# A change to a kernel

A Trainium2 kernel in raw Bass. Each change is traced through the code before it is run; then its result is given, and at the end why.

## The inputs

From the reference program:

~~~python
kernel_name = 'mk_conv_attn_hybrid_d2_conv_nchw128_r2_aab419'
~~~

The reference program's inputs, by name, type and shape:

~~~text
x: float32 [4, 64, 32, 32]
L0_conv_W_in_f: float32 [64, 256]
L0_conv_conv_w_f: float32 [128, 2]
L0_conv_conv_b_f: float32 [128]
L0_conv_W_x_f: float32 [128, 40]
L0_conv_W_dt_f: float32 [8, 128]
L0_conv_b_dt_f: float32 [128]
L0_conv_A_log_f: float32 [128, 16]
L0_conv_D_f: float32 [128]
L0_conv_W_out_f: float32 [128, 64]
L0_conv_W_in_b: float32 [64, 256]
L0_conv_conv_w_b: float32 [128, 2]
L0_conv_conv_b_b: float32 [128]
L0_conv_W_x_b: float32 [128, 40]
L0_conv_W_dt_b: float32 [8, 128]
L0_conv_b_dt_b: float32 [128]
L0_conv_A_log_b: float32 [128, 16]
L0_conv_D_b: float32 [128]
L0_conv_W_out_b: float32 [128, 64]
L0_conv_gn_gamma: float32 [64]
L0_conv_gn_beta: float32 [64]
L1_attn_Wq: float32 [64, 64]
L1_attn_Wk: float32 [64, 64]
L1_attn_Wv: float32 [64, 64]
L1_ffn_sigma: float32 [16]
L1_ffn_phi: float32 [2048, 16]
L1_ffn_M_u: float32 [4, 3, 64, 64]
L1_ffn_M_phi_plus: float32 [4, 16, 64, 64]
L1_ffn_M_phi_minus: float32 [4, 16, 64, 64]
L1_ffn_log_weights: float32 [4]
L1_ffn_gumbel: float32 [4]
~~~

## The kernel

This version passes the check below. Parts that the changes do not touch are left out, as marked.

~~~python
from contextlib import ExitStack
import concourse.bass as bass
from concourse import mybir
F32 = mybir.dt.float32
BF16 = mybir.dt.bfloat16
F32R = mybir.dt.float32r
ALU = mybir.AluOpType
ACT = mybir.ActivationFunctionType
AX = mybir.AxisListType
B = 4
C = 64
L = 1024
H = 512
D = 128
N = 16
R = 8
# ... lines 17 to 19 left out
DIRS = "fb"
DEEP = 4
PAIR = 4
DECAYS = 3
Y_LAG = 3
TILES = L // 128
SPANS = TILES // 2
SPAN = 2 * 128
EXPERTS = 4
# ... lines 29 to 36 left out
PARTS = 3
BC = 2 * N
DT_ROW = PARTS * BC
# ... lines 40 to 48 stand in the diff
        return
    engine.wait_ge(semaphore, count)
class Shared:
    pass
def attention_tensors(nc, ctx):
    def sb(name, shape, dt=F32):
        return ctx.enter_context(nc.sbuf_tensor(name, shape, dt))
    a = Shared()
    a.ident = sb("ident", [128, 128])
# ... lines 58 to 74 left out
def norm_tensors(nc, ctx):
    def sb(name, shape, dt=F32):
        return ctx.enter_context(nc.sbuf_tensor(name, shape, dt))
    g = Shared()
    g.cols = sb("gn_cols", [C, 2])
    g.both = sb("mixed_and_low", [128, L])
    g.mixed = g.both[0:C, :]
# ... lines 82 to 91 left out
def norm_squares(nc, act, g, b, junk, data):
    act.wait_ge(g.mixed_ready, b + 1)
    nc.scalar.activation(junk, data, ACT.Square, scale=GN_COUNT ** -0.5,
                         accum_out=g.sums[:, 1:2]).then_inc(g.squared_ready, 1)
# ... lines 96 to 115 left out
def norm_scale(nc, dve, g, b):
# ... lines 117 to 123 left out
    nc.vector.tensor_scalar(gn[:, 5:6], gn[:, 6:7], g.cols[:, 1:2], None, ALU.add).then_inc(g.ready, 1)
def norm_silu(nc, act, g, b):
    act.wait_ge(g.ready, b + 1)
    nc.scalar.activation(g.mixed[:, :], g.mixed[:, :], ACT.Silu, scale=g.gn[:, 4:5],
                         bias=g.gn[:, 5:6]).then_inc(g.act_ready, 1)
TOKEN_NORM = 5
def center_tokens(nc, dve, semaphore, count, v, cen, sq, small, lo=0, hi=TILES):
    v, cen, sq, small = v[:, lo:hi, :], cen[:, lo:hi, :], sq[:, lo:hi, :], small[:, :, lo:hi]
    def chain(step, instruction):
        instruction.then_inc(semaphore, 1)
        dve.wait_ge(semaphore, count + step)
# ... lines 135 to 139 left out
    nc.vector.tensor_scalar(small[:, 1, :], small[:, 1, :], 1.0 / C, LN_EPS, ALU.mult, ALU.add).then_inc(semaphore, 1)
def mamba_stage(nc, ins, a, g, e, x1):
    with ExitStack() as ctx:
        def sb(name, shape, dt=F32):
            return ctx.enter_context(nc.sbuf_tensor(name, shape, dt))
        def sem(name):
            return ctx.enter_context(nc.semaphore(name))
        x_pair = sb("x_pair", [2 * C, B, L + 1])
        x_flat = x_pair.rearrange("c b t -> c (b t)")
        packed_in = [sb(f"packed_in_{d}", [2 * C, 3, D]) for d in DIRS]
        w_in, taps, w_gate = ([p[:, j, :] for p in packed_in] for j in range(3))
        w_conv = [sb(f"w_conv_{d}", [2 * C, D]) for d in DIRS]
        packed_inner = [sb(f"packed_inner_{d}", [D, DT_ROW + R + C + N + 2]) for d in DIRS]
        w_x = [p[:, 0:DT_ROW + R] for p in packed_inner]
        w_out = [p[:, DT_ROW + R:DT_ROW + R + C] for p in packed_inner]
        a_log = [p[:, DT_ROW + R + C:DT_ROW + R + C + N] for p in packed_inner]
        cols = [p[:, DT_ROW + R + C + N:] for p in packed_inner]
# ... lines 157 to 163 stand in the diff
        bc_rows = nc.dram_tensor("bc_rows", (2, 2 * N, L), F32, kind="Internal").ap()
# ... lines 165 to 173 stand in the diff
        hidden = [sb(f"hidden_{i}", [D, L]) for i in range(DEEP)]
        b_wide = [sb(f"b_wide_{i}", [D, L]) for i in range(BC_DEEP)]
        c_wide = [sb(f"c_wide_{i}", [D, L]) for i in range(BC_DEEP)]
        drive = [sb(f"drive_{i}", [D, L]) for i in range(2)]
        prod = [sb(f"prod_{i}", [D, L]) for i in range(PAIR)]
        mixed = g.mixed
        xn_t = z_raw[0:C, :]
        cen, sq = (soft[:, j * H:(j + 1) * H].rearrange("p (i c) -> p i c", c=C) for j in range(2))
        xn = a.late[:, H:2 * H].rearrange("p (i c) -> p i c", c=C)
        ps_x = ctx.enter_context(nc.psum_tensor("ps_x", [128, L], F32))
        ps_d = ctx.enter_context(nc.psum_tensor("ps_d", [128, L], F32))
        ps_y = ctx.enter_context(nc.psum_tensor("ps_y", [128, L], F32))
        ps_w = ctx.enter_context(nc.psum_tensor("ps_w", [128, L], F32))
        names = """weights_in x_in z_taken consts w_conv_ready a_ready bc_out
# ... lines 188 to 200 stand in the diff
         ) = [sem(name) for name in names.split()]
        first_in = [sem(f"first_in_{d}") for d in DIRS]
        b_in = [sem(f"b_in_{i}") for i in range(BC_DEEP)]
        c_in = [sem(f"c_in_{i}") for i in range(BC_DEEP)]
        FIRST = 16 * 3, 16
        WEIGHTS = 16 * (2 * 3 + 1)
# ... lines 207 to 219 stand in the diff
            return own_states(last).index(s) % DECAYS
        def decay_freed(u, s, last=False):
            at = own_states(last).index(s) - DECAYS
            if at >= 0:
                return N * u + own_states(last)[at] + 1
            return N * (u - 1) + [p for p in own_states(False) if decay_slot(p) == at + DECAYS][-1] + 1
        def halves(t):
            return [t[:, h * H:(h + 1) * H] for h in range(L // H)]
        with nc.Block() as block:
            @block.sync
            def _(sp):
# ... lines 231 to 236 left out
                for i, d in enumerate(DIRS):
# ... lines 238 to 240 left out
                    sp.dma_start(w_dt[i][DT_ROW:DT_ROW + R, :], ins[f"W_dt_{d}"]).then_inc(weights_in, 16)
                    sp.dma_start(w_dt[i][DT_ROW + R:DT_ROW + R + 1, :], ins[f"b_dt_{d}"]).then_inc(weights_in, 16)
                sp.dma_start(g.cols[:, :], ins["gn_cols"]).then_inc(weights_in, 16)
# ... lines 244 to 254 left out
                def store_rows(u, i):
                    sp.wait_ge(dt_low_ready, u + 1)
                    at_least(sp, prod_ready, N * (u - 1))
                    sp.dma_start(bc_rows[i], dt_low[BC_ROW:BC_ROW + 2 * N, :]).then_inc(bc_out, 16)
                def drive_done(u, s):
                    if s in shared(u == 2 * B - 1):
# ... lines 261 to 279 stand in the diff
                        if s == 12 and u < 2 * B - 1:
                            store_rows(u + 1, 1 - i)
# ... lines 282 to 291 left out
            def _(pool):
                zeros = [x_pair[C:, :, 0:1], x_pair[0:C, :, L:], ident[:, :]]
                for i, part in enumerate(zeros):
                    nc.gpsimd.memset(part, 0.0).then_inc(consts, 1)
                    pool.wait_ge(consts, i + 1)
                nc.gpsimd.memset(dt_low[DT_ROW:, :], 1.0).then_inc(consts, 1)
# ... lines 298 to 303 left out
                for i, (part, value) in enumerate(((a.mask[:, :, :, :], 0.0), (a.mask_t[:, :, :, :], 0.0),
                                                   (e.quarter[:, :], 0.25))):
                    nc.gpsimd.memset(part, value).then_inc(a.zeros, 1)
# ... lines 307 to 320 left out
                nc.gpsimd.tensor_tensor(e.sigma4[:, :], e.sigma[:, :], e.quarter[:, :], ALU.pow).then_inc(e.softmax_ready, 1)
                def residual(b):
# ... lines 323 to 332 stand in the diff
                        for s in range(N):
                            n, k = u * N + s, i * N + s
                            pool.wait_ge(hidden_ready, n + 1)
                            pool.wait_ge(c_in[s % BC_DEEP], 16 * (u * (N // BC_DEEP) + s // BC_DEEP + 1))
                            at_least(pool, prod_summed, n - PAIR + 1)
# ... lines 338 to 346 stand in the diff
                                if i == 1 and s == 8:
                                    residual(b - 1)
# ... lines 349 to 351 left out
                            if i == 1 and last and s == 5:
                                pool.wait_ge(ln_step, TOKEN_NORM)
                                nc.gpsimd.tensor_tensor(a.small[:, 2, :], a.small[:, 1, :], a.minus_half[:, :],
# ... lines 355 to 361 stand in the diff
                batch(B - 1, last=True)
            @block.tensor
            def _(pe):
                def project(i, b, w, done, ps=ps_w):
                    for h, out in enumerate(halves(ps)):
                        mm = nc.tensor.matmul(out, w, x_flat[:, bass.ds(b * (L + 1) + i + h * H, H)], start=True, stop=True)
                    mm.then_inc(done, 1)
# ... lines 369 to 375 stand in the diff
                    scanned(u - 1, WIDE_SHARED[0])
                    project(i, b, w_conv[i][:, :], xp_ready)
# ... lines 378 to 384 stand in the diff
                    for h, out in enumerate(halves(ps_w)):
# ... lines 386 to 416 stand in the diff
                    for h, out in enumerate(halves(ps_y)):
                        for i in range(2):
                            mm = nc.tensor.matmul(out[0:C, :], w_out[i], halves(gated[i])[h],
                                                  start=(i == 0), stop=(i == 1))
                    mm.then_inc(out_ready, 1)
                def batch(b, first=False, last=False):
                    for i in range(2):
                        u = 2 * b + i
                        for s in range(N):
                            n, k = u * N + s, i * N + s
                            v, j, bv = u + 1, 1 - i, (b if i == 0 else b + 1)
                            ahead = not (last and i == 1)
# ... lines 429 to 441 stand in the diff
                                        pe.wait_ge(first_in[1], FIRST[1])
                                        pe.wait_ge(w_conv_ready, 2)
                                    if first and i == 1:
                                        pe.wait_ge(x_in, X_LOADS)
# ... lines 446 to 466 stand in the diff
                                                 x1[:, SPAN * delta + parity:SPAN * (delta + 1):2], ident[0:C, 0:C])
                    mm.then_inc(tok_psum, 1)
                def normed():
                    pe.wait_ge(xn_ready, 1)
                    pe.wait_ge(tok_ready, 1)
                    scanned(2 * B - 1, LAST_SHARE[-1])
                    for t in range(TILES):
                        mm = nc.tensor.transpose(ps_w[0:C, t * 128:(t + 1) * 128], xn[:, t, :], ident[:, :])
# ... lines 475 to 487 left out
                def values():
                    pe.wait_ge(k_ready, 1)
                    for t in range(TILES):
                        mm = nc.tensor.matmul(ps_w[:, t * C:(t + 1) * C], xn_t[:, t * 128:(t + 1) * 128], a.wv[:, :],
# ... lines 492 to 497 left out
                project(0, 0, w_conv[0][:, :], xp_ready)
                pe.wait_ge(weights_in, WEIGHTS)
# ... lines 500 to 508 stand in the diff
                batch(B - 1, last=True)
                for k in range(2 * N - Y_LAG, 2 * N):
                    sum_states(2 * N * (B - 1) + k, k)
# ... lines 512 to 514 left out
            def _(act):
                def take_z(u, i, first=False):
                    act.wait_ge(z_ready, u + 1)
                    if not first:
                        at_least(act, gate_ready, u)
# ... lines 520 to 528 stand in the diff
                    nc.scalar.activation(gate[i][:, :], z_raw[:, :], ACT.Silu).then_inc(gate_ready, 1)
                def norm_take(b):
                    act.wait_ge(out_ready, b + 1)
                    at_least(act, g.x1_ready, b)
                    at_least(act, g.rows_out, 16 * b)
                    nc.scalar.activation(mixed[:, :], ps_y[0:C, :], ACT.Copy, accum_out=g.sums[:, 0:1]).then_inc(g.mixed_ready, 1)
                def take_low(u, i):
# ... lines 536 to 538 left out
                    nc.scalar.activation(dt_low[BC_ROW:DT_ROW + R, :], ps_w[BC_ROW:DT_ROW + R, :],
                                         ACT.Copy).then_inc(dt_low_ready, 1)
                def softplus_exp(u, i, first=False, squared=0):
                    act.wait_ge(dt_psum_ready, u + 1)
                    at_least(act, g.squared_ready, squared)
# ... lines 544 to 550 stand in the diff
                    act.wait_ge(exp_ready, u + 2)
                    at_least(act, minus_one_ready, u - 1)
                    nc.scalar.activation(one_plus[:, :], soft[:, :], ACT.Identity, bias=1.0).then_inc(one_plus_ready, 1)
                    act.wait_ge(one_plus_ready, u + 1)
                    if not first:
                        act.wait_ge(gate_ready, u + 1)
                        nc.scalar.activation(z_raw[:, :], one_plus[:, :], ACT.Copy, bias=-1.0).then_inc(minus_one_ready, 1)
                    at_least(act, hidden_ready, N * (u - 1))
                    at_least(act, dtx_ready, u - 1)
                    nc.scalar.activation(dt[i][:, :], one_plus[:, :], ACT.Ln).then_inc(ln_ready, 1)
                def take_dt(u, i):
                    act.wait_ge(dt_summed, u)
                    nc.scalar.activation(dt[i][:, :], ps_w[:, :], ACT.Copy).then_inc(dt_ready, 1)
                def keep_dtx(u):
# ... lines 565 to 570 stand in the diff
                    nc.scalar.activation(decay[decay_slot(s, last)][:, :], dt[i][:, :], ACT.Exp,
                                         scale=a_neg[i][:, s:s + 1]).then_inc(decay_ready, 1)
                def shared_decay_of(u, i, s, taken, count):
                    act.wait_ge(taken, count)
                    nc.scalar.activation((ps_w if s in WIDE_SHARED else ps_d)[:, :], dt[i][:, :], ACT.Exp,
                                         scale=a_neg[i][:, s:s + 1]).then_inc(share_decay, 1)
                def batch(b, first=False, last=False):
                    for i in range(2):
                        u = 2 * b + i
                        v, j = u + 1, 1 - i
                        final = last and i == 1
                        for s in range(N):
# ... lines 583 to 596 stand in the diff
                                if s == 9:
                                    act.wait_ge(xnt_psum, 1)
                                    nc.scalar.activation(xn_t, ps_w[0:C, :], ACT.Copy).then_inc(xnt_ready, 1)
                                if s == 12:
                                    act.wait_ge(q_psum, 1)
                                    nc.scalar.activation(a.q_parts[:, :], ps_w[:, :], ACT.Copy,
                                                         scale=float(C) ** -0.5).then_inc(q_high_ready, 1)
                                if s == 15:
                                    act.wait_ge(k_psum, 1)
                                    nc.scalar.activation(a.k_high[:, :], ps_w[:, :], ACT.Copy).then_inc(k_high_ready, 1)
                                continue
                            if first and i == 0 and s == 1:
                                act.wait_ge(e.w_step, 2)
                                nc.scalar.activation(e.w[:, 2, :], e.w[:, 0, :], ACT.Exp,
                                                     bias=e.w[:, 1, 0:1]).then_inc(e.softmax_ready, 1)
                            if s == 2:
                                take_z(v, j, first=first and i == 0)
                                shared_decay_of(u, i, POOL_STATES[0], hidden_ready, u * N + POOL_STATES[0])
                                shared_decay_of(u, i, WIDE_SHARED[0], z_taken, v)
                            if s == 3:
                                if first and i == 0:
                                    act.wait_ge(z_kept, 1)
                                    nc.scalar.activation(gate[0][:, :], gate[0][:, :], ACT.Silu).then_inc(gate_ready, 1)
                                silu_gate(v, j)
                                if not first:
                                    if i == 0:
# ... lines 623 to 634 stand in the diff
                            if s == 10:
# ... lines 636 to 639 left out
                            if s == N - 1:
# ... lines 641 to 646 stand in the diff
                nc.scalar.preload_act_table_set("natural_log_exp_and_others")
                take_low(0, 0)
                act.wait_ge(a_log_ready, 2)
# ... lines 650 to 655 left out
                nc.scalar.activation(gate[0][:, :], ps_y[:, :], ACT.Copy).then_inc(z_kept, 1)
# ... lines 657 to 659 left out
                act.wait_ge(drive_ready, 1)
                keep_dtx(0)
# ... lines 662 to 667 stand in the diff
                batch(B - 1, last=True)
                norm_take(B - 1)
            @block.vector
            def _(dve):
                def first_dt():
                    dve.wait_ge(exp_ready, 2)
                    nc.vector.scalar_tensor_tensor(out=z_raw[:, :], in0=ps_w[:, :], scalar=0.0, in1=soft[:, :],
                                                   op0=ALU.max, op1=ALU.add).then_inc(sum_step, 1)
                    dve.wait_ge(one_plus_ready, 1)
                    dve.wait_ge(sum_step, 1)
                    nc.vector.scalar_tensor_tensor(out=z_raw[:, :], in0=one_plus[:, :], scalar=-1.0, in1=z_raw[:, :],
                                                   op0=ALU.add, op1=ALU.subtract).then_inc(sum_step, 1)
                    dve.wait_ge(ln_ready, 1)
# ... lines 681 to 702 stand in the diff
                    order = slice(None) if i == 0 else slice(None, None, -1)
                    if s in shared(final):
                        dve.wait_ge(share_decay, shared_before(u, s, final) + 1)
# ... lines 706 to 713 stand in the diff
                def center_x():
                    dve.wait_ge(tok_ready, 1)
                    center_tokens(nc, dve, ln_step, 0, a.tok, cen, sq, a.small)
                def norm_x():
                    dve.wait_ge(ln_rstd, 1)
                    nc.vector.tensor_tensor(xn, cen, a.small[:, 2, :].unsqueeze(2).to_broadcast([128, TILES, C]),
                                            ALU.mult).then_inc(xn_ready, 1)
                def split_q():
                    dve.wait_ge(q_high_ready, 1)
                    nc.vector.scalar_tensor_tensor(out=a.q_parts[C:, :], in0=ps_w[C:, :], scalar=float(C) ** -0.5,
# ... lines 724 to 732 left out
                def take_values():
                    dve.wait_ge(v_psum, 1)
                    nc.vector.tensor_copy(a.v_one[:, :, 0:C], ps_w[:, 0:H].rearrange("p (i c) -> p i c", i=TILES)
                                          ).then_inc(v_ready, 1)
                first_attention = {4: center_x, 6: norm_x, 13: split_q}
                def batch(b, first=False, last=False):
                    for i in range(2):
                        u = 2 * b + i
                        final = last and i == 1
                        if not (first and i == 0):
                            dve.wait_ge(dtx_kept, u + 1)
# ... lines 744 to 753 stand in the diff
                            if s == N - 2 and not final:
# ... lines 755 to 765 left out
                nc.vector.tensor_tensor(w_conv[0][:, :], w_in[0], taps[0], ALU.mult).then_inc(w_conv_ready, 1)
                dve.wait_ge(consts, CONSTS)
                dve.wait_ge(weights_in, WEIGHTS)
                for i in range(2):
                    nc.vector.tensor_scalar(a_log[i], a_log[i], A_LOG_MAX, None, ALU.min).then_inc(a_log_ready, 1)
                dve.wait_ge(first_in[1], FIRST[1])
                nc.vector.tensor_tensor(w_conv[1][:, :], w_in[1], taps[1], ALU.mult).then_inc(w_conv_ready, 1)
                dve.wait_ge(exp_ready, 1)
# ... lines 774 to 781 stand in the diff
                    batch(b)
# ... lines 783 to 787 left out
def attention_stage(nc, ins, a, g, e, x1, x2, u_all, u_high, u_low):
    with ExitStack() as ctx:
        def sb(name, shape, dt=F32):
            return ctx.enter_context(nc.sbuf_tensor(name, shape, dt))
        def sem(name):
            return ctx.enter_context(nc.semaphore(name))
        ident, small = a.ident, a.small
# ... lines 795 to 840 left out
        def halves(t):
            return [t[:, h * H:(h + 1) * H] for h in range(L // H)]
        with nc.Block() as block:
# ... lines 844 to 884 left out
            def _(pe):
# ... lines 886 to 894 left out
                def normed(b):
                    pe.wait_ge(xn_ready, b)
                    at_least(pe, k_ready, b - 1)
                    for i in range(TILES):
                        h, at = divmod(i * 128, H)
# ... lines 900 to 919 left out
                def scores(b, lo, hi):
# ... lines 921 to 923 left out
                    for c in range(lo, hi):
                        i, at, n = pieces[c]
# ... lines 926 to 972 left out
                def turn_back(b, d, rows, back):
                    half, at = divmod(SPAN * d, H)
# ... lines 975 to 981 left out
                def slot(b):
                    ahead, after = b + 1 < B, b + 2 < B
# ... lines 984 to 1049 left out
            def _(act):
# ... lines 1051 to 1105 left out
                def slot(b):
                    ahead, after = b + 1 < B, b + 2 < B
# ... lines 1108 to 1158 left out
            def _(dve):
# ... lines 1160 to 1210 left out
                def reduce(b, lo, hi):
                    for c in range(lo, hi):
                        i, at, n = pieces[c]
# ... lines 1214 to 1234 left out
                def output(b, d):
# ... lines 1236 to 1239 left out
                    for j in range(2):
                        last = nc.vector.scalar_tensor_tensor(out=x2[:, 2 * d + j, b, :], in0=got[:, j, 0:C],
# ... lines 1242 to 1244 left out
                def slot(b):
                    ahead, after = b + 1 < B, b + 2 < B
# ... lines 1247 to 1308 left out
def weight_tensors(nc, ctx):
    def sb(name, shape, dt=F32):
        return ctx.enter_context(nc.sbuf_tensor(name, shape, dt))
# ... lines 1312 to 1326 left out
def expert_tensors(nc, ctx, e):
    def sb(name, shape, dt=F32):
        return ctx.enter_context(nc.sbuf_tensor(name, shape, dt))
# ... lines 1330 to 1352 left out
        for half in (0, C):
# ... lines 1354 to 1358 left out
    for slot in range(2):
# ... lines 1360 to 1375 left out
def expert_weights(nc, dve, e):
# ... lines 1377 to 1388 left out
    at = 8 + EXPERTS - 1
# ... lines 1390 to 1398 left out
        which, i = divmod(j, EXPERTS)
# ... lines 1400 to 1445 left out
HEAD = 128
# ... lines 1447 to 1451 left out
def turn_tokens(nc, att, u_all, q, banks):
    for i in range(TILES):
        bank, at = divmod(128 * (i // 2), 2 * HEAD)
        mm = nc.tensor.transpose(banks[bank].rearrange("p (a i) -> p a i", a=2)[:, i % 2, at:at + 128],
                                 u_all[:, i, 2 * q:2 * q + 2, :].rearrange("p b c -> p (b c)"), att.ident[:, :])
# ... lines 1457 to 1464 left out
def add_out(nc, dst, w_block, data, first=False):
    return nc.tensor.matmul(dst, w_block, data, start=first, stop=True, skip_group_check=True)
def taps_and_residual(nc, att, e, x2, u_t, q):
# ... lines 1468 to 1470 left out
        add_out(nc, dst, w_block, data, first=bank not in cleared)
        cleared.add(bank)
    for a in range(2):
        for tap in range(AR_TAPS):
            parity = (a + tap) % 2
            back = (tap + parity - a) // 2
            def held(lo, hi):
# ... lines 1478 to 1490 left out
def expert_stage(nc, ins, att, e, x2, u_all, u_high, u_low, out):
# ... lines 1492 to 1497 left out
    with ExitStack() as ctx:
        def sb(name, shape, dt=F32):
            return ctx.enter_context(nc.sbuf_tensor(name, shape, dt))
        def sem(name):
            return ctx.enter_context(nc.semaphore(name))
# ... lines 1503 to 1687 left out
def kernel(**inputs):
# ... lines 1689 to 1695 left out
    for d in DIRS:
        w_in, conv_w, w_x = given[f"W_in_{d}"], given[f"conv_w_{d}"], given[f"W_x_{d}"]
# ... lines 1698 to 1721 left out
~~~

## The check

Each version is built for the chip and then run in the instruction-level simulator with its race detector on. The run must end, and the outputs must be finite and agree with the reference within bounds. A version can fail by a data race, a semaphore race, a deadlock, NaN or inf, wrong values, a read of memory that it has not written, or a refusal by the build. The simulator fills memory that was never written with NaN and refuses most reads of bytes that still belong to an earlier tile.

## Change 1, to the kernel above

~~~diff
--- before.py
+++ after.py
@@ -40,9 +40,11 @@
 BC_ROW = DT_ROW - BC
 BC_DEEP = 4
 POOL_STATES = (2, 3, 6, 9, 15)
+TURNED_STATES = (4, 7, 10)
 WIDE_SHARED = POOL_STATES[1:4]
 DRIVE_OF = {2: 0, 3: 1, 6: 0, 9: 1, 15: 0}
 SHARE = len(POOL_STATES)
+TURNED = len(TURNED_STATES)
 SHARE_AHEAD = 3
 def at_least(engine, semaphore, count):
     if isinstance(count, int) and count <= 0:
@@ -157,7 +159,7 @@
         w_dt = [sb(f"w_dt_{d}", [128, D]) for d in DIRS]
         a_neg = [sb(f"a_neg_{d}", [D, N]) for d in DIRS]
         ident = a.ident
-        xc = [sb(f"xc_{d}", [D, L]) for d in DIRS]
+        xc = sb("xc", [D, L])
         gate = [sb(f"gate_{d}", [D, L]) for d in DIRS]
         dt = [sb(f"dt_{d}", [D, L]) for d in DIRS]
         dtx = sb("dtx", [D, L])
@@ -165,9 +167,10 @@
         gated = [sb(f"gated_{d}", [D, L]) for d in DIRS]
         z_raw = sb("z_raw", [D, L])
         soft = sb("soft", [D, L])
-        rectified = sb("rectified", [D, L])
+        dtx_t = sb("dtx_t", [128, TILES, D])
+        drive_t = sb("drive_t", [128, TILES, D])
+        b_t = sb("b_t", [128, TILES, N])
         minus_ident = sb("minus_ident", [128, 128])
-        skip = [sb(f"skip_{d}", [D, D]) for d in DIRS]
         one_plus = a.late[:, 0:L]
         dt_low = g.both
         decay = [sb(f"decay_{i}", [D, L]) for i in range(DECAYS)]
@@ -188,13 +191,15 @@
             decay_ready drive_ready hidden_ready prod_ready prod_summed xp_ready xc_ready
             z_ready gate_ready xdb_ready dt_low_ready
             dt_psum_ready abs_ready exp_ready ln_ready relu_ready dt_ready dtx_ready dtx_kept gated_ready
-            out_ready a_log_ready one_plus_ready minus_one_ready dt_summed share_ready share_decay diag_ready minus_ready z_kept sum_step tok_psum tok_ready ln_step ln_rstd xn_ready
+            out_ready a_log_ready one_plus_ready minus_one_ready dt_summed share_ready share_decay skip_ready minus_ready z_kept sum_step
+            b_turned b_taken dtx_turned dtx_t_ready drive_t_ready drive_turned tok_psum tok_ready ln_step ln_rstd xn_ready
             xnt_psum xnt_ready q_psum q_high_ready q_ready k_psum k_high_ready k_ready v_psum v_ready"""
         (weights_in, x_in, z_taken, consts, w_conv_ready, a_ready, bc_out,
          decay_ready, drive_ready, hidden_ready, prod_ready, prod_summed, xp_ready, xc_ready,
          z_ready, gate_ready, xdb_ready, dt_low_ready,
          dt_psum_ready, abs_ready, exp_ready, ln_ready, relu_ready, dt_ready, dtx_ready, dtx_kept,
-         gated_ready, out_ready, a_log_ready, one_plus_ready, minus_one_ready, dt_summed, share_ready, share_decay, diag_ready, minus_ready, z_kept, sum_step,
+         gated_ready, out_ready, a_log_ready, one_plus_ready, minus_one_ready, dt_summed, share_ready, share_decay, skip_ready, minus_ready, z_kept, sum_step,
+         b_turned, b_taken, dtx_turned, dtx_t_ready, drive_t_ready, drive_turned,
          tok_psum, tok_ready, ln_step,
          ln_rstd, xn_ready, xnt_psum, xnt_ready, q_psum, q_high_ready, q_ready, k_psum, k_high_ready,
          k_ready, v_psum, v_ready,
@@ -207,13 +212,30 @@
         X_LOADS = 16 * 2
         CONSTS = 7
         AHEAD = 2
-        LAST_SHARE = POOL_STATES[2:3]
+        LAST_SHARE = (2, 6)
+        LAST_TURNED = (7,)
         def shared(last):
             return LAST_SHARE if last else POOL_STATES
+        def turned(last):
+            return LAST_TURNED if last else TURNED_STATES
         def driven_before(u, s, last=False):
+            return (N - SHARE - TURNED) * u + s - sum(p < s for p in shared(last) + turned(last))
+        def decayed_before(u, s, last=False):
             return (N - SHARE) * u + s - sum(p < s for p in shared(last))
         def shared_before(u, s, last=False):
             return SHARE * u + sum(p < s for p in shared(last))
+        def turned_before(u, s, last=False):
+            return TURNED * u + sum(p < s for p in turned(last))
+        def spread_order(last):
+            return [(i, s) for i in range(2) for s in range(N) if s not in turned(last and i == 1)]
+        SLOT_ORDER = (0, 1, 2, 3) * 2 + (0, 1, 2) + (0, 1, 2, 3) * 3 + (0, 1, 2)
+        def b_slot(i, s, last):
+            at = spread_order(last).index((i, s))
+            return SLOT_ORDER[at] if at < len(SLOT_ORDER) else at - len(SLOT_ORDER)
+        def b_loads(b, i, s, last):
+            slot = b_slot(i, s, last)
+            rank = sum(b_slot(j, p, last) == slot for j, p in spread_order(last) if (j, p) < (i, s))
+            return 16 * (b * SLOT_ORDER.count(slot) + rank + 1)
         def own_states(last):
             return [s for s in range(N) if s not in shared(last)]
         def decay_slot(s, last=False):
@@ -261,19 +283,23 @@
                         sp.wait_ge(share_ready, shared_before(u, s, u == 2 * B - 1) + 1)
                     else:
                         sp.wait_ge(drive_ready, driven_before(u, s, u == 2 * B - 1) + 1)
+                held = {}
                 def spread(wide, row, done):
                     sp.dma_start(wide[:, :], bass.AP(bc_rows.tensor, row * L, [[0, 128], [1, L]])).then_inc(done, 16)
                 def spread_b(u, i, s):
-                    if u or s >= BC_DEEP:
-                        drive_done(*divmod(u * N + s - BC_DEEP, N))
-                    spread(b_wide[s % BC_DEEP], i * 2 * N + s, b_in[s % BC_DEEP])
+                    slot = b_slot(i, s, u // 2 == B - 1)
+                    if slot in held:
+                        drive_done(*held[slot])
+                    held[slot] = u, s
+                    spread(b_wide[slot], i * 2 * N + s, b_in[slot])
                 def spread_c(u, i, s):
                     at_least(sp, prod_ready, u * N + s - BC_DEEP + 1)
                     spread(c_wide[s % BC_DEEP], i * 2 * N + N + s, c_in[s % BC_DEEP])
                 def unit(u, i):
                     sp.wait_ge(bc_out, 16 * (u + 1))
                     for s in range(N):
-                        spread_b(u, i, s)
+                        if s not in turned(u == 2 * B - 1):
+                            spread_b(u, i, s)
                         if u or s:
                             before, state = divmod(u * N + s - 1, N)
                             spread_c(before, before % 2, state)
@@ -323,10 +349,11 @@
                     pool.wait_ge(g.act_ready, b + 1)
                     nc.gpsimd.tensor_tensor(x1[:, bass.ds(b * L, L)], mixed[:, :], x_flat[0:C, bass.ds(b * (L + 1), L)],
                                             ALU.add).then_inc(g.x1_ready, 1)
-                def share(u, s):
-                    pool.wait_ge(dtx_kept, u + 1)
-                    pool.wait_ge(b_in[s % BC_DEEP], 16 * (u * (N // BC_DEEP) + s // BC_DEEP + 1))
-                    nc.gpsimd.tensor_tensor(drive[DRIVE_OF[s]][:, :], dtx[:, :], b_wide[s % BC_DEEP][:, :], ALU.mult).then_inc(share_ready, 1)
+                def share(b, i, s, last=False):
+                    slot = b_slot(i, s, last)
+                    pool.wait_ge(dtx_kept, 2 * b + i + 1)
+                    pool.wait_ge(b_in[slot], b_loads(b, i, s, last))
+                    nc.gpsimd.tensor_tensor(drive[DRIVE_OF[s]][:, :], dtx[:, :], b_wide[slot][:, :], ALU.mult).then_inc(share_ready, 1)
                 def batch(b, first=False, last=False):
                     for i in range(2):
                         u = 2 * b + i
@@ -338,9 +365,9 @@
                             nc.gpsimd.tensor_tensor(prod[k % PAIR][:, :], hidden[k % DEEP][:, :],
                                                     c_wide[s % BC_DEEP][:, :], ALU.mult).then_inc(prod_ready, 1)
                             if s + SHARE_AHEAD in shared(last and i == 1):
-                                share(u, s + SHARE_AHEAD)
+                                share(b, i, s + SHARE_AHEAD, last)
                             if s + SHARE_AHEAD - N in shared(last and i == 0) and not (last and i == 1):
-                                share(u + 1, s + SHARE_AHEAD - N)
+                                share(b + i, 1 - i, s + SHARE_AHEAD - N, last)
                             if not first:
                                 if i == 0 and s == 12:
                                     norm_rstd(nc, pool, g, a.minus_half, b - 1)
@@ -355,7 +382,7 @@
                                                         ALU.pow).then_inc(ln_rstd, 1)
                 pool.wait_ge(first_in[0], FIRST[0])
                 pool.wait_ge(x_in, X_LOADS)
-                share(0, POOL_STATES[0])
+                share(0, 0, POOL_STATES[0])
                 batch(0, first=True)
                 with pool.Fori(1, B - 1) as b:
                     batch(b)
@@ -369,7 +396,7 @@
                 def scanned(u, s):
                     pe.wait_ge(hidden_ready, N * u + s + 1)
                 def gate_in(u, i, b):
-                    pe.wait_ge(dtx_ready, u)
+                    pe.wait_ge(dtx_t_ready, 2 * u)
                     project(i, b, w_gate[i], z_ready)
                 def conv_in(u, i, b):
                     pe.wait_ge(z_taken, u)
@@ -378,7 +405,7 @@
                 def low_rank(u, i):
                     pe.wait_ge(xc_ready, u + 1)
                     for h, out in enumerate(halves(ps_w)):
-                        mm = nc.tensor.matmul(out[0:DT_ROW + R, :], w_x[i], halves(xc[i])[h], start=True, stop=True)
+                        mm = nc.tensor.matmul(out[0:DT_ROW + R, :], w_x[i], halves(xc)[h], start=True, stop=True)
                     mm.then_inc(xdb_ready, 1)
                 def dt_in(u, i):
                     pe.wait_ge(dt_low_ready, u + 1)
@@ -386,31 +413,46 @@
                         mm = nc.tensor.matmul(out, w_dt[i][DT_ROW:DT_ROW + R + 1, :],
                                               halves(dt_low)[h][DT_ROW:DT_ROW + R + 1, :], start=True, stop=True)
                     mm.then_inc(dt_psum_ready, 1)
-                def add_part(w, part, start=False, stop=False):
+                def add_part(w, part):
                     for h, out in enumerate(halves(ps_w)):
-                        mm = nc.tensor.matmul(out, w[:, :], halves(part)[h], start=start, stop=stop)
+                        mm = nc.tensor.matmul(out, w[:, :], halves(part)[h], start=False, stop=True, skip_group_check=True)
                     return mm
-                def add_rectified(u):
-                    pe.wait_ge(abs_ready, u + 1)
+                def add_exponential(u):
                     pe.wait_ge(relu_ready, u)
-                    add_part(ident, rectified, start=True)
-                def add_exponential(u):
                     pe.wait_ge(exp_ready, u + 2)
                     add_part(ident, soft)
                 def add_logarithm(u, i):
                     pe.wait_ge(minus_one_ready, u)
                     add_part(minus_ident, z_raw)
                     pe.wait_ge(ln_ready, u + 1)
-                    add_part(ident, dt[i], stop=True).then_inc(dt_summed, 1)
-                def skip_in(u, i):
-                    at_least(pe, gated_ready, u)
+                    add_part(ident, dt[i]).then_inc(dt_summed, 1)
+                def turn_dtx(u):
+                    def turn(half):
+                        for t in range(half * SPANS, (half + 1) * SPANS):
+                            mm = nc.tensor.transpose(ps_w[:, t * 128:(t + 1) * 128], dtx[:, t * 128:(t + 1) * 128], ident[:, :])
+                        mm.then_inc(dtx_turned, 1)
+                    pe.wait_ge(dtx_kept, u + 1)
+                    turn(1)
+                    for t in range(TILES):
+                        mm = nc.tensor.transpose(ps_w[:, t * C:(t + 1) * C], dt_low[BC_ROW:, t * 128:(t + 1) * 128],
+                                                 ident[BC_ROW:, BC_ROW:])
+                    mm.then_inc(b_turned, 1)
+                    pe.wait_ge(b_taken, u + 1)
+                    turn(0)
+                def turn_drive(u, s, last=False):
+                    scanned(u, s - 2)
+                    for half in range(2):
+                        pe.wait_ge(drive_t_ready, 2 * turned_before(u, s, last) + half + 1)
+                        for t in range(half * SPANS, (half + 1) * SPANS):
+                            mm = nc.tensor.transpose(ps_d[:, t * 128:(t + 1) * 128], drive_t[:, t, :], ident[:, :])
+                    mm.then_inc(drive_turned, 1)
+                def sum_states(n, k, seeded=None):
+                    pe.wait_ge(prod_ready, n + 1)
+                    if seeded is not None:
+                        pe.wait_ge(skip_ready, seeded + 1)
                     for h, out in enumerate(halves(ps_y)):
-                        nc.tensor.matmul(out, skip[i][:, :], halves(xc[i])[h], start=True, stop=False)
-                def sum_states(n, k):
-                    pe.wait_ge(prod_ready, n + 1)
-                    for h, out in enumerate(halves(ps_y)):
-                        mm = nc.tensor.matmul(out, ident[:, :], halves(prod[k % PAIR])[h], start=False,
-                                              stop=(k % N == N - 1))
+                        mm = nc.tensor.matmul(out, ident[:, :], halves(prod[k % PAIR])[h], start=False, stop=True,
+                                              skip_group_check=True)
                     mm.then_inc(prod_summed, 1)
                 def out_product(b):
                     pe.wait_ge(gated_ready, 2 * b + 2)
@@ -429,13 +471,16 @@
                             if s == Y_LAG:
                                 if i == 0 and not first:
                                     out_product(b - 1)
+                                if Y_LAG + 1 in turned(not ahead):
+                                    turn_drive(u, Y_LAG + 1, not ahead)
+                                if i == 0 and not first:
                                     conv_in(v, j, bv)
-                                    pe.wait_ge(g.mixed_ready, b)
-                                skip_in(u, i)
                             if s == 13 and ahead:
                                 add_logarithm(v, j)
                             if not (first and k < Y_LAG):
-                                sum_states(n - Y_LAG, (k - Y_LAG) % (2 * N))
+                                sum_states(n - Y_LAG, (k - Y_LAG) % (2 * N), u if s == Y_LAG else None)
+                            if s > Y_LAG and s + 1 in turned(not ahead):
+                                turn_drive(u, s + 1, not ahead)
                             if ahead:
                                 if s == 2:
                                     if first and i == 0:
@@ -446,21 +491,21 @@
                                     gate_in(v, j, bv)
                                 if s == Y_LAG and (i == 1 or first):
                                     conv_in(v, j, bv)
-                                if s == (7 if i == 1 or first else 5):
+                                if s == (7 if i == 1 or first else 6):
                                     scanned(u, WIDE_SHARED[1])
                                     low_rank(v, j)
                                 if s == 10:
                                     scanned(u, WIDE_SHARED[2])
                                     dt_in(v, j)
-                                if s == 11:
-                                    add_rectified(v)
                                 if s == 12:
                                     add_exponential(v)
+                                if s == N - 1:
+                                    turn_dtx(v)
                             elif s in first_attention:
                                 first_attention[s]()
                 def tokens():
                     pe.wait_ge(g.squared_ready, B - 1)
-                    pe.wait_ge(dtx_ready, 2 * B)
+                    pe.wait_ge(dtx_t_ready, 2 * 2 * B)
                     for t in range(TILES):
                         delta, parity = divmod(t, 2)
                         mm = nc.tensor.transpose(ps_w[:, t * C:(t + 1) * C],
@@ -500,9 +545,8 @@
                 low_rank(0, 0)
                 dt_in(0, 0)
                 project(0, 0, w_gate[0], z_ready, ps=ps_y)
-                pe.wait_ge(diag_ready, 2)
                 pe.wait_ge(minus_ready, 1)
-                pe.wait_ge(z_kept, 1)
+                turn_dtx(0)
                 batch(0, first=True)
                 with pe.Fori(1, B - 1) as b:
                     batch(b)
@@ -520,9 +564,11 @@
                     nc.scalar.activation(z_raw[:, :], ps_w[:, :], ACT.Copy).then_inc(z_taken, 1)
                 def silu_input(u, i):
                     act.wait_ge(xp_ready, u + 1)
-                    at_least(act, dtx_ready, u - 1)
-                    at_least(act, prod_summed, N * (u - 2) + 1)
-                    nc.scalar.activation(xc[i][:, :], ps_w[:, :], ACT.Silu, bias=cols[i][:, 0:1]).then_inc(xc_ready, 1)
+                    at_least(act, dtx_ready, u)
+                    nc.scalar.activation(xc[:, :], ps_w[:, :], ACT.Silu, bias=cols[i][:, 0:1]).then_inc(xc_ready, 1)
+                def skip_in(u, i):
+                    at_least(act, gated_ready, u)
+                    nc.scalar.activation(ps_y[:, :], xc[:, :], ACT.Copy, scale=cols[i][:, 1:2]).then_inc(skip_ready, 1)
                 def silu_gate(u, i):
                     act.wait_ge(z_taken, u)
                     at_least(act, gated_ready, u - 1)
@@ -544,7 +590,7 @@
                     at_least(act, dt_summed, u - 1)
                     nc.scalar.activation(soft[:, :], ps_w[:, :], ACT.Abs).then_inc(abs_ready, 1)
                     if not first:
-                        nc.scalar.activation(rectified[:, :], ps_w[:, :], ACT.Relu).then_inc(relu_ready, 1)
+                        nc.scalar.activation(ps_w[:, :], ps_w[:, :], ACT.Relu).then_inc(relu_ready, 1)
                     act.wait_ge(abs_ready, u + 1)
                     nc.scalar.activation(soft[:, :], soft[:, :], ACT.Exp, scale=-1.0).then_inc(exp_ready, 1)
                 def softplus_ln(u, i, first=False):
@@ -565,6 +611,24 @@
                     act.wait_ge(dtx_ready, u + 1)
                     at_least(act, share_ready, SHARE * u)
                     nc.scalar.activation(dtx[:, :], ps_x[:, :], ACT.Copy).then_inc(dtx_kept, 1)
+                def take_turned(u):
+                    def take(n, half):
+                        act.wait_ge(dtx_turned, 2 * u + n + 1)
+                        nc.scalar.activation(dtx_t[:, half * SPANS:(half + 1) * SPANS, :].rearrange("p t d -> p (t d)"),
+                                             ps_w[:, half * H:(half + 1) * H], ACT.Copy).then_inc(dtx_t_ready, 1)
+                    take(0, 1)
+                    act.wait_ge(b_turned, u + 1)
+                    nc.scalar.activation(b_t[:, :, :], ps_w[:, 0:H].rearrange("p (t c) -> p t c", c=C)[:, :, 0:N],
+                                         ACT.Copy).then_inc(b_taken, 1)
+                    take(1, 0)
+                def scale_drive(u, s, last=False):
+                    act.wait_ge(b_taken, u + 1)
+                    act.wait_ge(dtx_t_ready, 2 * u + 2)
+                    at_least(act, drive_turned, turned_before(u, s, last))
+                    for t in range(TILES):
+                        part = nc.scalar.activation(drive_t[:, t, :], dtx_t[:, t, :], ACT.Copy, scale=b_t[:, t, s:s + 1])
+                        if t % SPANS == SPANS - 1:
+                            part.then_inc(drive_t_ready, 1)
                 def decay_of(u, i, s, last=False):
                     act.wait_ge(dt_ready, u + 1)
                     at_least(act, hidden_ready, decay_freed(u, s, last))
@@ -583,14 +647,19 @@
                             t = s + AHEAD
                             if t < N and t not in shared(final):
                                 decay_of(u, i, t, final)
+                            if t in turned(final) and t != TURNED_STATES[0]:
+                                scale_drive(u, t, final)
                             if t == N and not final:
                                 decay_of(v, j, 0, last and i == 0)
                             if final:
+                                if s == 2:
+                                    shared_decay_of(u, i, LAST_SHARE[0], hidden_ready, u * N + LAST_SHARE[0])
                                 if s == 3:
+                                    skip_in(u, i)
                                     act.wait_ge(tok_psum, 1)
                                     nc.scalar.activation(a.tok[:, :, :].rearrange("p i c -> p (i c)"), ps_w[:, 0:H],
                                                          ACT.Copy).then_inc(tok_ready, 1)
-                                    shared_decay_of(u, i, LAST_SHARE[0], tok_ready, 1)
+                                    shared_decay_of(u, i, LAST_SHARE[1], tok_ready, 1)
                                 if s == 6:
                                     norm_silu(nc, act, g, b - 1)
                                     nc.scalar.preload_act_table_set("natural_log_exp_and_others")
@@ -623,12 +692,13 @@
                                         norm_take(b - 1)
                                     else:
                                         norm_silu(nc, act, g, b - 1)
+                                skip_in(u, i)
                                 silu_input(v, j)
                                 nc.scalar.preload_act_table_set("natural_log_exp_and_others")
                             if s == 4:
                                 shared_decay_of(u, i, WIDE_SHARED[1], xc_ready, v + 1)
                             if s == 6 and i == 0 and not first:
-                                norm_squares(nc, act, g, b - 1, rectified[0:C, :], mixed[:, :])
+                                norm_squares(nc, act, g, b - 1, soft[0:C, :], mixed[:, :])
                             if s == 7:
                                 take_low(v, j)
                                 shared_decay_of(u, i, WIDE_SHARED[2], dt_low_ready, v + 1)
@@ -641,6 +711,9 @@
                                 shared_decay_of(u, i, POOL_STATES[4], hidden_ready, u * N + POOL_STATES[4])
                                 keep_dtx(v)
                                 decay_of(v, j, 1, last and i == 0)
+                                take_turned(v)
+                                if TURNED_STATES[0] in turned(last and i == 0):
+                                    scale_drive(v, TURNED_STATES[0], last and i == 0)
                 nc.scalar.preload_act_table_set("silu_and_others")
                 act.wait_ge(weights_in, WEIGHTS)
                 silu_input(0, 0)
@@ -662,6 +735,8 @@
                 act.wait_ge(consts, CONSTS)
                 nc.scalar.activation(a.ident_r[:, :], ident[:, :], ACT.Copy).then_inc(a.idents, 1)
                 nc.scalar.activation(a.ident_bf[:, :], ident[:, :], ACT.Copy).then_inc(a.idents, 1)
+                take_turned(0)
+                scale_drive(0, TURNED_STATES[0])
                 batch(0, first=True)
                 with act.Fori(1, B - 1) as b:
                     batch(b)
@@ -681,22 +756,23 @@
                     dve.wait_ge(sum_step, 2)
                     nc.vector.tensor_tensor(dt[0][:, :], dt[0][:, :], z_raw[:, :], ALU.subtract).then_inc(dt_ready, 1)
                     dve.wait_ge(dt_ready, 1)
-                    nc.vector.tensor_tensor(ps_x[:, :], dt[0][:, :], xc[0][:, :], ALU.mult).then_inc(dtx_ready, 1)
+                    nc.vector.tensor_tensor(ps_x[:, :], dt[0][:, :], xc[:, :], ALU.mult).then_inc(dtx_ready, 1)
                     dve.wait_ge(dtx_ready, 1)
                 def dt_x(u, i):
                     dve.wait_ge(dt_ready, u + 1)
                     dve.wait_ge(dtx_kept, u)
                     dve.wait_ge(drive_ready, driven_before(u - 1, N - 2) + 1)
-                    nc.vector.tensor_tensor(ps_x[:, :], ps_w[:, :], xc[i][:, :], ALU.mult).then_inc(dtx_ready, 1)
+                    nc.vector.tensor_tensor(ps_x[:, :], ps_w[:, :], xc[:, :], ALU.mult).then_inc(dtx_ready, 1)
                 def gate_of(u, i, b):
                     dve.wait_ge(prod_summed, N * (u + 1))
                     dve.wait_ge(gate_ready, u + 1)
                     at_least(dve, out_ready, b if i == 0 else b - 1)
                     nc.vector.tensor_tensor(gated[i][:, :], ps_y[:, :], gate[i][:, :], ALU.mult).then_inc(gated_ready, 1)
-                def drive_step(u, s, final):
-                    at_least(dve, hidden_ready, u * N + s - (s - 1 in shared(final) and s - 1 in WIDE_SHARED))
-                    dve.wait_ge(b_in[s % BC_DEEP], 16 * (u * (N // BC_DEEP) + s // BC_DEEP + 1))
-                    nc.vector.tensor_tensor(ps_d[:, :], ps_x[:, :], b_wide[s % BC_DEEP][:, :], ALU.mult).then_inc(drive_ready, 1)
+                def drive_step(b, i, s, last):
+                    slot = b_slot(i, s, last)
+                    at_least(dve, hidden_ready, (2 * b + i) * N + s)
+                    dve.wait_ge(b_in[slot], b_loads(b, i, s, last))
+                    nc.vector.tensor_tensor(ps_d[:, :], ps_x[:, :], b_wide[slot][:, :], ALU.mult).then_inc(drive_ready, 1)
                 def scan_step(u, i, s, final):
                     n, k = u * N + s, i * N + s
                     at_least(dve, prod_ready, n - DEEP + 1)
@@ -706,8 +782,11 @@
                         dve.wait_ge(share_ready, shared_before(u, s, final) + 1)
                         left, right = (ps_w if s in WIDE_SHARED else ps_d), drive[DRIVE_OF[s]]
                     else:
-                        dve.wait_ge(decay_ready, driven_before(u, s, final) + 1)
-                        dve.wait_ge(drive_ready, driven_before(u, s, final) + 1)
+                        dve.wait_ge(decay_ready, decayed_before(u, s, final) + 1)
+                        if s in turned(final):
+                            dve.wait_ge(drive_turned, turned_before(u, s, final) + 1)
+                        else:
+                            dve.wait_ge(drive_ready, driven_before(u, s, final) + 1)
                         left, right = decay[decay_slot(s, final)], ps_d
                     nc.vector.tensor_tensor_scan(hidden[k % DEEP][:, order], left[:, order], right[:, order], 0.0, ALU.mult,
                                                  ALU.add).then_inc(hidden_ready, 1)
@@ -744,10 +823,8 @@
                         for s in range(N):
                             if first and i == 0 and s == 1:
                                 dve.wait_ge(dtx_kept, 1)
-                            if s in shared(final) and s in WIDE_SHARED:
-                                drive_step(u, s + 1, final)
-                            elif s not in shared(final) and not (s - 1 in shared(final) and s - 1 in WIDE_SHARED):
-                                drive_step(u, s, final)
+                            if s not in shared(final) + turned(final):
+                                drive_step(b, i, s, last)
                             scan_step(u, i, s, final)
                             if s == 1 and not (first and i == 0):
                                 gate_of(u - 1, 1 - i, b)
@@ -774,8 +851,6 @@
                 for i in range(2):
                     nc.vector.tensor_scalar(a_neg[i][:, :], a_neg[i][:, :], -1.0, None, ALU.mult).then_inc(a_ready, 1)
                 nc.vector.tensor_scalar(minus_ident[:, :], ident[:, :], -1.0, None, ALU.mult).then_inc(minus_ready, 1)
-                for i in range(2):
-                    nc.vector.tensor_scalar(skip[i][:, :], ident[:, :], cols[i][:, 1:2], None, ALU.mult).then_inc(diag_ready, 1)
                 first_dt()
                 batch(0, first=True)
                 with dve.Fori(1, B - 1) as b:
~~~

### Trace

1. The diff in order.
   - Constants: `TURNED_STATES = (4, 7, 10)` and its count.
   - Buffers: `xc` becomes one buffer; `rectified` and `skip` go; `dtx_t`, `drive_t`, `b_t` come.
   - Semaphores: `diag_ready` becomes `skip_ready`, and six are added.
   - Counting helpers: `driven_before`, `decayed_before`, `turned_before`, `b_slot`, `b_loads`; `LAST_SHARE` becomes (2, 6).
   - SP: `spread_b` skips turned states and tracks slots in `held`.
   - Pool: `share` takes b and i.
   - PE: `gate_in` waits on `dtx_t_ready`; `add_part` always accumulates; `turn_dtx` and `turn_drive` are new; `skip_in` and the `g.mixed_ready` wait go.
   - ACT: `skip_in` writes `ps_y`; Relu works in place in `ps_w`; `take_turned` and `scale_drive` are new; the `norm_squares` junk moves to `soft`.
   - DVE: `drive_step` and `scan_step` are recounted.

2. Space. Per partition, 4096 (one `xc`) + 4096 (`rectified`) + 1024 (`skip`) go, and 4096 + 4096 + 512 come. The total shrinks by 512 bytes.

3. Do the b slots agree? `spread_order(False)` has 13 + 13 = 26 entries, and `SLOT_ORDER` has 8 + 3 + 12 + 3 = 26. In unit i=0 the states 0,1,2,3,5,6,8,9,11,12,13,14,15 take slots 0,1,2,3,0,1,2,3,0,1,2,0,1. State 15 reuses the slot of state 12, and Pool asks for it at s=12, after scan 12, so `drive_ready` has been met. In i=1, state 0 takes slot 2, held by state 13. The next batch starts at slot 0, held by state 13 of i=1. The last batch has 28 entries, and the two extra take slots 0 and 1. `b_loads` counts batch loads plus rank under the same order. The waits agree.

4. Do the counts agree? Driven states are 0,1,5,8,11..14, eight per unit, and `N - SHARE - TURNED` = 8. `driven_before(u-1, 14) + 1` = 8(u-1) + 7 + 1 = 8u. Decays are 11 per unit. In the final unit, shared 2 and 6 give `shared_before` 35 and 36, and turned 7 gives 21. ACT issues the state 2 decay at s=2 and the state 6 decay at s=3, in that order. These close.

5. Turning dtx. PE waits `dtx_kept`, turns half 1 into bank 1 of `ps_w`, then B into bank 0, and `pe.wait_ge(b_taken, u + 1)` precedes `turn(0)`. ACT takes bank 1, then B, then bank 0, each on its own count. `dt_low` rows 64..127 were written by `take_low` and the ones memset. `gate_in(v)` waits `dtx_t_ready` 2v, and `tokens` waits 16 = 2 × 8 units. Bank use is ordered.

6. Turned drives. `turn_drive(u, 7)` waits scan 5, and state 6 keeps its decay in `ps_w`, so `ps_d` is free. States 4 and 10 follow 3 and 9 likewise. DVE's `drive_step` at 5, 8, 11 waits the previous scan. `drive_t` is rewritten only after `drive_turned`. `scale_drive(10)` at ACT s=8 needs PE's s=6, which needs scan 5 and drives already made. No cycle appears.

7. Does accumulation onto ScalarE data hold? The Trainium skill's PSUM page says ScalarE writes leave `has_written` alone and a matmul without the first flag adds where the bit is set. `dt_in` with `start=True` sets both `ps_w` banks. The first `project(..., ps=ps_y)` sets all of `ps_y`, and `out_product`'s second matmul leaves its columns set. The seed is added to, not lost.

8. Is `ps_y` ordered around the seed? DVE's gate read is covered by `at_least(act, gated_ready, u)`, and PE waits `skip_ready` u+1. For i=0 after the first batch, ACT runs `norm_take(b-1)`, reading `ps_y[0:C, :]` and signalling `g.mixed_ready`, and then `skip_in(u, i)`, writing `ps_y`. `skip_in` waits only on `gated_ready`, which predates `out_product`. The removed PE line `pe.wait_ge(g.mixed_ready, b)` was what ordered the overwrite before; nothing printed replaces it.

9. Is a same-engine read followed by a write left bare elsewhere? `skip_in(u)` reads `xc`; `silu_input(v)` then writes `xc` after `xp_ready` and `dtx_ready`. For i=0 after the first batch PE's `conv_in` precedes the `sum_states` that waits on `skip_ready`, so `xp_ready` does not imply the read is done. In `softplus_exp`, Abs reads `ps_w` and Relu writes `ps_w` next; `act.wait_ge(abs_ready, u + 1)` stands only after the Relu.

10. Does queue order close these? The Trainium skill gives ScalarE a strict FIFO queue, but also says back-to-back ACTIVATEs overlap by about 93 ns; it does not say outright that a later write is ordered behind an earlier read. The kernel's own lines treat this pair as needing a wait. `shared_decay_of(..., z_taken, v)` has ACT wait for its own read of `ps_w` before rewriting it, as do `xc_ready`, `dt_low_ready` and `tok_ready`. On DVE, `drive_step` waits `hidden_ready` before rewriting the `ps_d` its own scan read. The three new pairs lack such a wait. The finding is probable rather than certain, as it rests on whether FIFO order alone counts.

11. Remaining places. `norm_squares` into `soft`: the earlier reader was PE's `add_exponential`, and ACT has since passed `dt_summed`, so it closes. The later Abs waits `squared_ready`. The dropped `z_kept` wait on PE is covered since ACT waits it at s=3 before `skip_in(0)`. `dtx` is rewritten only after a chain through later PE work.

12. Weighing. Counts, slots, banks across engines, space and deadlock all close. What stays open are the unordered ACT pairs: Abs then in-place Relu on `ps_w`, `skip_in` then `silu_input` on `xc`, and `norm_take` then `skip_in` on `ps_y`. The forecast is a data race on one of these, with a pass possible if in-order issue on one engine is accepted for a write after a read.

Verdict before the run: it fails with a data race (chance of passing: 45 in 100).

### Result

The version failed with a data race.

~~~text
RaceCondition: Single-core race (core 0)
WRITE(ps_y) without proper synchronization with prior op READ(ps_y) which is Activation instruction #146, but this WRITE is only synchronized with Activation instructions through #141.
Prior Instruction I-2556 : ACT Activation wait:S[gn_rows_out]>=R[Activation_tmp_2553] out=[dt.float32@mixed_and_low_set:[[1024, 64], [1, 1024]], dt.float32@gn_sums_set:[[2, 64], [1, 1]]] in=[dt.float32@ps_y_set:[[1024, 64], [1, 1024]], 0, 1, 0] func=ActivationFunctionType.Copy  update:S[gn_mixed_ready]++1
Current Instruction I-2558 : ACT Activation wait:S[gated_ready]>=R[Activation_tmp_2515] out=[dt.float32@ps_y_set:[[1024, 128], [1, 1024]]] in=[dt.float32@xc_set:[[1024, 128], [1, 1024]], 0, dt.float32@packed_inner_f_set+185:[[186, 128], [1, 1]], 0] func=ActivationFunctionType.Copy  update:S[skip_ready]++1
~~~

## Trying a fix

Steps 8 and 9 found it. I-2556 is `norm_take`'s read of `ps_y` (#146); I-2558 is `skip_in`'s overwrite, synchronized only through #141. ACT must await `g.mixed_ready`. The same slip on `xc` needs `skip_ready`, and the in-place Relu needs `abs_ready` first.

~~~diff
--- before.py
+++ after.py
@@ -566,4 +566,5 @@
                     act.wait_ge(xp_ready, u + 1)
                     at_least(act, dtx_ready, u)
+                    at_least(act, skip_ready, u)
                     nc.scalar.activation(xc[:, :], ps_w[:, :], ACT.Silu, bias=cols[i][:, 0:1]).then_inc(xc_ready, 1)
                 def skip_in(u, i):
@@ -590,7 +591,7 @@
                     at_least(act, dt_summed, u - 1)
                     nc.scalar.activation(soft[:, :], ps_w[:, :], ACT.Abs).then_inc(abs_ready, 1)
+                    act.wait_ge(abs_ready, u + 1)
                     if not first:
                         nc.scalar.activation(ps_w[:, :], ps_w[:, :], ACT.Relu).then_inc(relu_ready, 1)
-                    act.wait_ge(abs_ready, u + 1)
                     nc.scalar.activation(soft[:, :], soft[:, :], ACT.Exp, scale=-1.0).then_inc(exp_ready, 1)
                 def softplus_ln(u, i, first=False):
@@ -691,4 +692,5 @@
                                     if i == 0:
                                         norm_take(b - 1)
+                                        act.wait_ge(g.mixed_ready, b)
                                     else:
                                         norm_silu(nc, act, g, b - 1)
~~~

`norm_take(b - 1)` raises `g.mixed_ready` to b before `skip_in` writes. `skip_in(u - 1)` raises `skip_ready` to u before `silu_input(u)`, and Abs raises `abs_ready` to u + 1 before Relu. Each wait names an instruction already issued on ACT, so no cycle arises, and no buffer grows. The remaining risk is a second race in the repeated or last batch, such as in the final unit's new sharing, which this stop would have hidden. Chance of passing: 75 in 100.

The patched version stopped with an error in the simulator.

~~~text
RuntimeError: Attempt to update semaphore #200 result_ready_0 but uncleared and last updated by c_in_3
~~~

### A second try, on top of the first

The race on `ps_y` is gone and the simulator gets further; a fault that it hid now shows. Semaphore #200, last updated as `c_in_3`, is updated as `result_ready_0`, a name of a part not printed, without a clear between. `c_in_3` is the last semaphore `mamba_stage` takes, so its `ExitStack` frees it first. Likely freed numbers return only once unused ones run out, and the change tips the total over: `skip_ready` replaces `diag_ready`, but six names are new. A repair must give six back. `turn_dtx` and `turn_drive` raise theirs in PE order, six per unit; `take_turned` and `scale_drive` in ACT order, nine per unit. One semaphore each serves, saving four. `sum_step` can follow `minus_ready` on DVE. `exp_ready` already covers `relu_ready`, since Exp follows Relu.

~~~diff
--- before.py
+++ after.py
@@ -191,14 +191,14 @@
             decay_ready drive_ready hidden_ready prod_ready prod_summed xp_ready xc_ready
             z_ready gate_ready xdb_ready dt_low_ready
-            dt_psum_ready abs_ready exp_ready ln_ready relu_ready dt_ready dtx_ready dtx_kept gated_ready
-            out_ready a_log_ready one_plus_ready minus_one_ready dt_summed share_ready share_decay skip_ready minus_ready z_kept sum_step
-            b_turned b_taken dtx_turned dtx_t_ready drive_t_ready drive_turned tok_psum tok_ready ln_step ln_rstd xn_ready
+            dt_psum_ready abs_ready exp_ready ln_ready dt_ready dtx_ready dtx_kept gated_ready
+            out_ready a_log_ready one_plus_ready minus_one_ready dt_summed share_ready share_decay skip_ready minus_ready z_kept
+            dtx_turned dtx_t_ready tok_psum tok_ready ln_step ln_rstd xn_ready
             xnt_psum xnt_ready q_psum q_high_ready q_ready k_psum k_high_ready k_ready v_psum v_ready"""
         (weights_in, x_in, z_taken, consts, w_conv_ready, a_ready, bc_out,
          decay_ready, drive_ready, hidden_ready, prod_ready, prod_summed, xp_ready, xc_ready,
          z_ready, gate_ready, xdb_ready, dt_low_ready,
-         dt_psum_ready, abs_ready, exp_ready, ln_ready, relu_ready, dt_ready, dtx_ready, dtx_kept,
-         gated_ready, out_ready, a_log_ready, one_plus_ready, minus_one_ready, dt_summed, share_ready, share_decay, skip_ready, minus_ready, z_kept, sum_step,
-         b_turned, b_taken, dtx_turned, dtx_t_ready, drive_t_ready, drive_turned,
+         dt_psum_ready, abs_ready, exp_ready, ln_ready, dt_ready, dtx_ready, dtx_kept,
+         gated_ready, out_ready, a_log_ready, one_plus_ready, minus_one_ready, dt_summed, share_ready, share_decay, skip_ready, minus_ready, z_kept,
+         dtx_turned, dtx_t_ready,
          tok_psum, tok_ready, ln_step,
          ln_rstd, xn_ready, xnt_psum, xnt_ready, q_psum, q_high_ready, q_ready, k_psum, k_high_ready,
@@ -397,5 +397,5 @@
                     pe.wait_ge(hidden_ready, N * u + s + 1)
                 def gate_in(u, i, b):
-                    pe.wait_ge(dtx_t_ready, 2 * u)
+                    pe.wait_ge(dtx_t_ready, 9 * (u - 1) + 3)
                     project(i, b, w_gate[i], z_ready)
                 def conv_in(u, i, b):
@@ -419,5 +419,4 @@
                     return mm
                 def add_exponential(u):
-                    pe.wait_ge(relu_ready, u)
                     pe.wait_ge(exp_ready, u + 2)
                     add_part(ident, soft)
@@ -437,14 +436,14 @@
                         mm = nc.tensor.transpose(ps_w[:, t * C:(t + 1) * C], dt_low[BC_ROW:, t * 128:(t + 1) * 128],
                                                  ident[BC_ROW:, BC_ROW:])
-                    mm.then_inc(b_turned, 1)
-                    pe.wait_ge(b_taken, u + 1)
+                    mm.then_inc(dtx_turned, 1)
+                    pe.wait_ge(dtx_t_ready, 9 * u + 2)
                     turn(0)
                 def turn_drive(u, s, last=False):
                     scanned(u, s - 2)
                     for half in range(2):
-                        pe.wait_ge(drive_t_ready, 2 * turned_before(u, s, last) + half + 1)
+                        pe.wait_ge(dtx_t_ready, 3 * (u + 1) + 2 * turned_before(u, s, last) + half + 1)
                         for t in range(half * SPANS, (half + 1) * SPANS):
                             mm = nc.tensor.transpose(ps_d[:, t * 128:(t + 1) * 128], drive_t[:, t, :], ident[:, :])
-                    mm.then_inc(drive_turned, 1)
+                    mm.then_inc(dtx_turned, 1)
                 def sum_states(n, k, seeded=None):
                     pe.wait_ge(prod_ready, n + 1)
@@ -506,5 +505,5 @@
                 def tokens():
                     pe.wait_ge(g.squared_ready, B - 1)
-                    pe.wait_ge(dtx_t_ready, 2 * 2 * B)
+                    pe.wait_ge(dtx_t_ready, 9 * (2 * B - 1) + 3)
                     for t in range(TILES):
                         delta, parity = divmod(t, 2)
@@ -593,5 +592,5 @@
                     act.wait_ge(abs_ready, u + 1)
                     if not first:
-                        nc.scalar.activation(ps_w[:, :], ps_w[:, :], ACT.Relu).then_inc(relu_ready, 1)
+                        nc.scalar.activation(ps_w[:, :], ps_w[:, :], ACT.Relu)
                     nc.scalar.activation(soft[:, :], soft[:, :], ACT.Exp, scale=-1.0).then_inc(exp_ready, 1)
                 def softplus_ln(u, i, first=False):
@@ -615,20 +614,19 @@
                 def take_turned(u):
                     def take(n, half):
-                        act.wait_ge(dtx_turned, 2 * u + n + 1)
+                        act.wait_ge(dtx_turned, 6 * u + 2 * n + 1)
                         nc.scalar.activation(dtx_t[:, half * SPANS:(half + 1) * SPANS, :].rearrange("p t d -> p (t d)"),
                                              ps_w[:, half * H:(half + 1) * H], ACT.Copy).then_inc(dtx_t_ready, 1)
                     take(0, 1)
-                    act.wait_ge(b_turned, u + 1)
+                    act.wait_ge(dtx_turned, 6 * u + 2)
                     nc.scalar.activation(b_t[:, :, :], ps_w[:, 0:H].rearrange("p (t c) -> p t c", c=C)[:, :, 0:N],
-                                         ACT.Copy).then_inc(b_taken, 1)
+                                         ACT.Copy).then_inc(dtx_t_ready, 1)
                     take(1, 0)
                 def scale_drive(u, s, last=False):
-                    act.wait_ge(b_taken, u + 1)
-                    act.wait_ge(dtx_t_ready, 2 * u + 2)
-                    at_least(act, drive_turned, turned_before(u, s, last))
+                    act.wait_ge(dtx_t_ready, 9 * u + 3)
+                    act.wait_ge(dtx_turned, 3 * (u + 1) + turned_before(u, s, last))
                     for t in range(TILES):
                         part = nc.scalar.activation(drive_t[:, t, :], dtx_t[:, t, :], ACT.Copy, scale=b_t[:, t, s:s + 1])
                         if t % SPANS == SPANS - 1:
-                            part.then_inc(drive_t_ready, 1)
+                            part.then_inc(dtx_t_ready, 1)
                 def decay_of(u, i, s, last=False):
                     act.wait_ge(dt_ready, u + 1)
@@ -750,11 +748,11 @@
                     dve.wait_ge(exp_ready, 2)
                     nc.vector.scalar_tensor_tensor(out=z_raw[:, :], in0=ps_w[:, :], scalar=0.0, in1=soft[:, :],
-                                                   op0=ALU.max, op1=ALU.add).then_inc(sum_step, 1)
+                                                   op0=ALU.max, op1=ALU.add).then_inc(minus_ready, 1)
                     dve.wait_ge(one_plus_ready, 1)
-                    dve.wait_ge(sum_step, 1)
+                    dve.wait_ge(minus_ready, 2)
                     nc.vector.scalar_tensor_tensor(out=z_raw[:, :], in0=one_plus[:, :], scalar=-1.0, in1=z_raw[:, :],
-                                                   op0=ALU.add, op1=ALU.subtract).then_inc(sum_step, 1)
+                                                   op0=ALU.add, op1=ALU.subtract).then_inc(minus_ready, 1)
                     dve.wait_ge(ln_ready, 1)
-                    dve.wait_ge(sum_step, 2)
+                    dve.wait_ge(minus_ready, 3)
                     nc.vector.tensor_tensor(dt[0][:, :], dt[0][:, :], z_raw[:, :], ALU.subtract).then_inc(dt_ready, 1)
                     dve.wait_ge(dt_ready, 1)
@@ -787,5 +785,5 @@
                         dve.wait_ge(decay_ready, decayed_before(u, s, final) + 1)
                         if s in turned(final):
-                            dve.wait_ge(drive_turned, turned_before(u, s, final) + 1)
+                            dve.wait_ge(dtx_turned, 3 * (u + 1) + turned_before(u, s, final) + 1)
                         else:
                             dve.wait_ge(drive_ready, driven_before(u, s, final) + 1)
~~~

The semaphore total returns to that of the version before the change, so the later stage should again find unused numbers. Each merged semaphore has one producing engine with a fixed order, so increments that a wait does not count follow the counted ones. In the last unit, state 7 needs 3 * 8 + 21 + 1 = 46 on `dtx_turned`. The risks are a slip in the recount, a use in a left-out line, and the inferred order in which numbers return. Chance of passing: 80 in 100.

The patched version passed the check.

The pass confirms that the `ps_y` race is cured and that six fewer semaphores suffice. That freed numbers return only when unused ones run out is a guess. That all six had to be given back, as the try says, is not shown; fewer may have been enough. No hunk was run alone, so the `xc` and Relu waits are unproven, and the patched version was not run on a chip. "six per unit" and "nine per unit" fail in the last unit: `LAST_TURNED = (7,)` gives four and five. Relu loses its own signal, so PE's wait on `exp_ready` covers it only because Exp comes after it on ACT.

## Why change 1 failed

Before the change PE overwrote `ps_y` only after `pe.wait_ge(g.mixed_ready, b)`, and the change deleted that wait. The message gives the deciding rule: queue position on ACT alone does not order this write after this read. As step 10 notes, ScalarE's queue is strict FIFO, yet back-to-back ACTIVATEs overlap by about 93 ns. Whether the write could catch the read is not settled by that, so harm on a chip is unclear.

The second fault has its own rule. A NeuronCore has 256 semaphores, by the Trainium skill, of which some are reserved, and the simulator refuses an update to a number that an earlier owner left uncleared. A stage that adds names can therefore break a later stage that it does not touch. Going back to the earlier number of names was enough to pass.

Several signals can share one semaphore where each increment that a wait does not count is ordered after the wait, or after the increments that it does count. Here each merged semaphore is raised by the compute instructions of one engine in a fixed order, which gives the second.

The trace in hindsight. The verdict of a data race was right, and step 8 decided it with the inadequate `gated_ready` wait and the removed `g.mixed_ready` wait. Steps 9 and 10 supplied the same-engine rule, left as probable; the message confirms it for this pair.

The trace missed the second fault. Step 1 notes that six semaphores are added, but step 2 totals only bytes, and no step sets the semaphores against what the whole kernel can hold.

Step 11 on `soft` leans partly on left-out call sites, and its `dtx` chain is asserted without lines.

To carry over. When an overwrite of a PSUM buffer moves from PE to ScalarE, check that the wait on the buffer's last reader moves with it, even when that reader is an earlier ScalarE activation. When a change adds semaphores, count them over all the stages of the kernel, as is done for bytes.
